# A change to a kernel

A Trainium2 kernel in Tile for eight cores. Each change is traced through the code before it is run; then its result is given, and at the end why.

## The inputs

From the reference program:

~~~python
kernel_name = 'mk_adaln_d1_jaxref_r8_ab5333'
~~~

The reference program's inputs, by name, type and shape, before any split over the cores:

~~~text
L0_attn_input_: bfloat16 [4, 512, 256]
L0_attn_in_proj_w: bfloat16 [2112, 256]
L0_attn_conv1d_weight: bfloat16 [1536, 1, 4]
L0_attn_conv1d_bias: bfloat16 [1536]
L0_attn_z_bias: bfloat16 [512]
L0_attn_D: bfloat16 [64]
L0_attn_out_proj_w: bfloat16 [256, 512]
L0_ffn_Wg1: bfloat16 [8, 256]
L0_ffn_Wg2: bfloat16 [8, 8]
L0_ffn_Wup: bfloat16 [8, 128, 256]
L0_ffn_bup: bfloat16 [8, 128]
L0_ffn_Wdown: bfloat16 [8, 256, 128]
L0_ffn_bdown: bfloat16 [8, 256]
L0_c: bfloat16 [4, 256]
L0_wmod: bfloat16 [256, 1536]
~~~

## The kernel

This version passes the check below.

~~~python
import contextlib
import numpy as np
import ml_dtypes
import concourse.bass as bass
from concourse import mybir
from concourse.kernels.custom_comms.operand import DstId, remote_transfer
from concourse.libnrt import PhysicalAddress, get_dma_mask_from_physical, logical_to_physical_core_id
F32 = mybir.dt.float32
BF = mybir.dt.bfloat16
ALU = mybir.AluOpType
ACT = mybir.ActivationFunctionType
RG = [list(range(8))]
P = 128
DT_CAP = 16.0
def input_shard_spec():
    return {
        "L0_attn_input_": ("core_a", ("core_b", "hbm"), None),
        "L0_c": ("core_a", None),
        "L0_attn_z_bias": (("core_a", "core_b", "hbm"),),
        "L0_attn_D": (("core_a", "core_b", "hbm"),),
        "L0_attn_out_proj_w": ("hbm", ("core_a", "core_b")),
        "L0_ffn_Wup": (("core_a", "core_b", "hbm"), None, None),
        "L0_ffn_Wdown": (("core_a", "core_b", "hbm"), None, None),
    }
(A0, B1, U, WB, WA, WC, ONE, NEG, MASKA, PERM, NCM) = (0, 4, 7, 8, 9, 10, 11, 12, 13, 14, 15)
(EA, EB, EU, ED, EWB, EWA, EWC, EX, NE) = (0, 4, 7, 8, 9, 10, 11, 12, 13)
def _const_mats():
    m = np.zeros((NCM, P, P), np.float32)
    t = np.arange(P)
    for i in range(4):
        for z in range(P):
            ref = 32 * (z // 32) + 8 * i + 3
            if z <= ref + 4:
                m[A0 + i, (t > z) & (t <= ref), z] = -1.0
                m[A0 + i, (t > ref) & (t <= z), z] = 1.0
    for j in range(1, 4):
        for z in range(32 * j):
            m[B1 + j - 1, (t > z) & (t < 32 * j), z] = -1.0
        m[NEG, j - 1, 32 * j:] = -1.0e4
    for s in range(P):
        m[WB, (t >= 32 * (s // 32)) & (t <= s), s] = -1.0
        m[WC, t <= s, s] = -1.0
        m[U, t > s, s] = -1.0
        m[MASKA, (t <= s) & (t // 32 == s // 32), s] = 1.0
        j, i, r = s // 32, (s // 8) % 4, s % 8
        q = 32 * i + 8 * j + r
        ref = 32 * j + 8 * i + 3
        m[WA, (t > ref) & (t <= s), q] = -1.0
        m[WA, (t > s) & (t <= ref), q] = 1.0
        m[PERM, q, s] = 1.0
    m[ONE] = -1.0
    return np.ascontiguousarray(m.transpose(1, 0, 2)).astype(ml_dtypes.bfloat16)
def _idents():
    i2 = np.concatenate([np.eye(P), np.tile(np.eye(64), (2, 1))], 1)
    return i2.astype(ml_dtypes.bfloat16)
def kernel(tc, ins, outs):
    nc = tc.nc
    out = outs[0]
    V, S_, T_, G_ = nc.vector, nc.scalar, nc.tensor, nc.gpsimd
    x_in = ins["L0_attn_input_"]
    w_in = ins["L0_attn_in_proj_w"]
    cm_d = nc.inline_tensor(_const_mats(), name="cmats")
    id_d = nc.inline_tensor(_idents(), name="idents")
    idf_d = nc.inline_tensor(np.eye(P, dtype=np.float32), name="idf")
    with contextlib.ExitStack() as st:
        wp = st.enter_context(tc.sbuf_pool(name="wp", bufs=1))
        sp = st.enter_context(tc.sbuf_pool(name="sp", bufs=2))
        pe_ = st.enter_context(tc.psum_pool(name="pe_", bufs=4))
        pl_ = st.enter_context(tc.psum_pool(name="pl_", bufs=4))
        def psb(name, dt=F32, late=False):
            pool = pl_ if late else pe_
            return pool.tile([P, 512 if dt == F32 else 1024], dt, name=name, tag="late" if late else "early")
        def w(shape, name, dt=BF):
            return wp.tile(shape, dt, name=name)
        xt = w([P, 2, 256], "xt")
        nc.sync.dma_start(out=xt[:], in_=x_in[:, :, :].rearrange("k s d -> s k d"))
        idt = w([P, 192], "idt")
        nc.sync.dma_start(out=idt[:], in_=id_d[:, :])
        c4 = w([4, P], "c4")
        nc.scalar.dma_start(out=c4[:], in_=ins["L0_c"][:, :].rearrange("k (t p) -> (k t) p", p=P))
        wmod = w([P, 2, 512], "wmod")
        wm_v = ins["L0_wmod"][:, :].rearrange("(t p) c -> p t c", p=P)
        nc.scalar.dma_start(out=wmod[:], in_=wm_v[:, :, 0:512])
        cm = w([P, NCM, P], "cm")
        nc.scalar.dma_start(out=cm[:], in_=cm_d[:, :, :])
        idb = idt[:, 0:128]
        pid = nc.sync.partition_id()
        wn = w([64, 4, 256], "wn")
        nc.sync.dma_start(out=wn[:], in_=w_in[0:2048, :].rearrange("(i r) d -> r i d", i=4)[bass.ds(pid * 64, 64)])
        wdtn = w([8, 256], "wdtn")
        nc.sync.dma_start(out=wdtn[:], in_=w_in[bass.ds(pid * 8 + 2048, 8), :])
        cw = w([64, 3, 5], "cw")
        cwv = ins["L0_attn_conv1d_weight"][:, :, :].rearrange("(i r) o k -> r i (o k)", i=3)
        cbv = ins["L0_attn_conv1d_bias"][0:1536].rearrange("(i r o) -> r i o", i=3, o=1)
        zbn = w([1, 64], "zbn")
        dbc = w([P, 8], "dbc")
        with nc.allow_non_contiguous_dma(reason="tiny"):
            nc.sync.dma_start(out=cw[:, :, 0:4], in_=cwv[bass.ds(pid * 64, 64)])
            nc.sync.dma_start(out=cw[:, :, 4:5], in_=cbv[bass.ds(pid * 64, 64)])
            nc.sync.dma_start(out=zbn[:], in_=ins["L0_attn_z_bias"][0:64].rearrange("(o c) -> o c", o=1))
            nc.sync.dma_start(out=dbc[:], in_=ins["L0_attn_D"][0:8].rearrange("(o h) -> o h", o=1).to_broadcast([P, 8]))
        wupn = w([P, 256], "wupn")
        wdnn = w([P, 2, P], "wdnn")
        won = w([P, P], "won")
        wg1 = w([8, 256], "wg1")
        wg2 = w([P, 8, 8], "wg2")
        bup = w([P, P], "bup")
        bdn = w([P, 256], "bdn")
        idf = w([P, P], "idf_s", F32)
        wmodB = w([P, 2, 1024], "wmodB")
        mhalf = w([P, 1], "mhalf", F32)
        G_.memset(mhalf[:], -0.5)
        def layernorm(dst, src, halves=1):
            bs = sp.tile([P, 6], F32, name="bs")
            mv = sp.tile([P, 2], F32, name="mv")
            V.bn_stats(out=bs[:], in_=src)
            V.bn_aggr(out=mv[:], in_=bs[:])
            rs = sp.tile([P, 1], F32, name="rs")
            ve = sp.tile([P, 1], F32, name="ve")
            V.tensor_scalar(out=ve[:], in0=mv[:, 1:2], scalar1=1e-5, scalar2=None, op0=ALU.add)
            pw_ = G_.tensor_tensor(out=rs[:], in0=ve[:], in1=mhalf[:], op=ALU.pow)
            n = 256 // halves
            for i in range(halves):
                V.tensor_scalar(out=dst[:, n * i:n * i + n], in0=src[:, n * i:n * i + n], scalar1=mv[:, 0:1], scalar2=rs[:],
                                op0=ALU.subtract, op1=ALU.mult)
            return pw_
        pcT = psb("pcT", BF)
        T_.transpose(pcT[:, 0:4], c4[:], idb[0:4, 0:4])
        scT = w([P, 2, 2], "scT")
        S_.activation(out=scT[:].rearrange("p t k -> p k t"), in_=pcT[:, 0:4].rearrange("p (k t) -> p k t", k=2), func=ACT.Silu)
        def mod_cols(wt, n, late=False):
            pm = psb("pmod", late=late)
            for t in range(n):
                for kt in range(2):
                    T_.matmul(pm[:, 2 * t:2 * t + 2], lhsT=wt[:, kt, 128 * t: 128 * t + 128], rhs=scT[:, kt, :],
                              start=kt == 0, stop=kt == 1)
            return pm[:, 0:2 * n].rearrange("p (t k) -> p t k", k=2), pm
        pm, _ = mod_cols(wmod, 4)
        sa = w([P, 2, 2], "sa", F32)
        ca = w([P, 2, 2], "ca", F32)
        S_.copy(out=sa[:], in_=pm[:, 0:2])
        S_.activation(out=ca[:], in_=pm[:, 2:4], func=ACT.Identity, bias=1.0)
        hA = []
        for k in range(2):
            xn = sp.tile([P, 256], BF, name="xn")
            pow1 = layernorm(xn[:], xt[:, k, :])
            pt = [psb(f"pt{t}", BF, late=t == 1) for t in range(2)]
            hm = w([P, 2, P], f"hm{k}")
            for t in range(2):
                T_.transpose(pt[t][:, 0:128], xn[:, 128 * t:128 * t + 128], idb)
            hm_v = V.tensor_scalar(out=hm[:, 0, :], in0=pt[0][:, 0:128], scalar1=ca[:, 0, k:k + 1], scalar2=sa[:, 0, k:k + 1], op0=ALU.mult, op1=ALU.add)
            S_.activation(out=hm[:, 1, :], in_=pt[1][:, 0:128], func=ACT.Identity, scale=ca[:, 1, k:k + 1], bias=sa[:, 1, k:k + 1])
            h = w([P, 8, 2, P], f"hA{k}")
            hA.append(h)
            with tc.collective(replica_groups=RG, shared_outs=[h[:]], sems=1, stream=f"h{k}") as cc:
                (recv,) = cc.sems
                inc = cc.remote_dma_broadcast_einops(h[:].rearrange("p r t s -> p r (t s)"), hm[:].rearrange("p t s -> p (t s)"),
                                                     remote_sem=recv, repeat="R p f -> S p R f")
                cc.wait_inc(recv, inc, acquire=[h[:]])
        one1 = w([P, 1], "one1", F32)
        S_.activation(out=one1[:], in_=hm[:, 1, 0:1], func=ACT.Softplus)
        ag1 = [i for i in nc.cur_bb.bb.instructions if isinstance(i, mybir.InstRemoteDMABroadcastHostgenTriggerAnt)][-1]
        gall = [w([P, 4, 256], f"gall{k}") for k in range(4)]
        pwm = psb("pwm")
        for i in range(7):
            T_.matmul(pwm[:, 0:128], lhsT=idb, rhs=idb, start=True, stop=True)
        pw = psb("pw", BF)
        pwv = pw[:, 0:528].rearrange("p (t c) -> p t c", t=2)
        for kt in range(2):
            for i, lo in ((1, 0), (0, 64), (2, 128), (3, 200)):
                T_.transpose(pwv[:, kt, lo:lo + 64], wn[:, i, 128 * kt:128 * kt + 128], idb[0:64, 0:64])
        for kt in range(2):
            T_.transpose(pwv[:, kt, 192:200], wdtn[:, 128 * kt:128 * kt + 128], idb[0:8, 0:8])
        WT = w([P, 2, 264], "WT")
        V.tensor_copy(out=WT[:, :, 0:200], in_=pwv[:, :, 0:200])
        V.tensor_copy(out=WT[:, :, 200:264].rearrange("p t (q h) -> p t h q", q=8), in_=pwv[:, :, 200:264].rearrange("p t (h q) -> p t h q", h=8))
        zbt = w([P, 72], "zbt")
        def late_memset(t, val=0.0):
            with tc.issue_after(pow1.ins):
                G_.memset(t, val)
        late_memset(zbt[:])
        with tc.issue_after(hm_v.ins):
            V.tensor_scalar(out=zbt[0:1, 8:72].rearrange("o (q h) -> o h q", q=8), in0=zbn[:].rearrange("o (h q) -> o h q", h=8),
                            scalar1=-1.0, scalar2=None, op0=ALU.mult)
        pcw = psb("pcw")
        for r in range(2):
            T_.matmul(pcw[64 * r:64 * r + 64, 0:15], lhsT=idb[0:64, 0:64], rhs=cw[:].rearrange("p i k -> p (i k)"), start=True, stop=True)
        cwf = w([P, 3, 5], "cwf", F32)
        V.tensor_copy(out=cwf[0:64, 0, :], in_=pcw[0:64, 5:10])
        V.tensor_copy(out=cwf[64:128, 0, :], in_=pcw[64:128, 0:5])
        V.tensor_copy(out=cwf[0:64, 1, :], in_=pcw[0:64, 0:5])
        V.tensor_copy(out=cwf[64:128, 1, :], in_=pcw[64:128, 5:10])
        V.tensor_copy(out=cwf[:, 2, :], in_=pcw[:, 10:15])
        dg = w([P, 2, 4, 64], "dg")
        for v in range(2):
            V.tensor_tensor(out=dg[:, v], in0=idt[:, 128:192].unsqueeze(1).to_broadcast([P, 4, 64]),
                            in1=cwf[:, 2 * v, 0:4].unsqueeze(2).to_broadcast([P, 4, 64]), op=ALU.mult)
        t1pre = [w([P, 2, 515], f"t1pre{k}") for k in range(2)]
        cpre = [w([P, 515], f"cpre{k}") for k in range(2)]
        for k in range(2):
            late_memset(t1pre[k][:, :, 0:3])
            late_memset(cpre[k][:, 0:3])
        zero = w([P, 512], "zero")
        late_memset(zero[:])
        dtt = w([P, 2, 8, 8], "dtt", F32)
        dtc = w([P, 128], "dtc")
        E = w([P, NE, 128], "E")
        al = w([P, 2, 8, 8], "al", F32)
        zs = [w([P, 8, 64], f"zs{k}", F32) for k in range(2)]
        szs = [w([P, 8, 64], f"sz{k}") for k in range(2)]
        def zdt(k):
            pzs = []
            for b in range(2):
                pz = psb("pz", late=True)
                pzv = pz[:, 0:288].rearrange("p (s c) -> p s c", s=4)
                for s in range(4):
                    for kt in range(2):
                        T_.matmul(pzv[:, s], lhsT=hA[k][:, 4 * b + s, kt, :], rhs=WT[:, kt, 192:264], start=s == 0 and kt == 0, stop=False,
                                  skip_group_check=True)
                T_.matmul(pzv, lhsT=cm[:, ONE, :], rhs=zbt[:].unsqueeze(1).to_broadcast([P, 4, 72]), start=False, stop=True, skip_group_check=True)
                V.tensor_copy(out=al[:, k, 4 * b:4 * b + 4, :], in_=pzv[:, :, 0:8])
                pzs.append(pzv)
            def zcopy(copy):
                for b in range(2):
                    copy(out=zs[k][:, 4 * b:4 * b + 4, :], in_=pzs[b][:, :, 8:72])
            return zcopy
        def proj_mm(k, a):
            h = hA[k]
            pp = psb("pp", late=k == 1 or a == 2)
            if a < 2:
                for kt in range(2):
                    T_.matmul(pp[:].rearrange("p (q s) -> p q s", q=4), lhsT=WT[:, kt, 0:128], rhs=h[:, 4 * a:4 * a + 4, kt, :],
                              start=kt == 0, stop=kt == 1)
                return lambda e: e(out=t1pre[k][:, a, 3:515], in_=pp[:])
            for kt in range(2):
                for a in range(2):
                    T_.matmul(pp[64 * a:64 * a + 64, :].rearrange("p (q s) -> p q s", q=4), lhsT=WT[:, kt, 128:192],
                              rhs=h[:, 4 * a:4 * a + 4, kt, :], start=kt == 0, stop=kt == 1)
            return lambda e: e(out=cpre[k][:, 3:515], in_=pp[:])
        st8 = {}
        chunks = (0, 1, 6, 7, 2, 3, 4, 5)
        pos = [chunks.index(i) for i in range(8)]
        def group(t, g):
            return t.rearrange("p (u s) c -> p u s c", s=2)[:, (slice(0, 4, 3), slice(1, 3))[g]]
        po_ = []
        def pool(f, *a):
            with tc.issue_after(po_[-1].ins):
                po_.append(f(*a))
        def warm(pt, n):
            for _ in range(n):
                T_.matmul(pt[:], lhsT=idb, rhs=zero[:], start=True, stop=True)
        def conv_mm(k):
            T1 = w([P, 2, 512], f"T1{k}")
            Cs = w([P, 512], f"Cs{k}")
            pc = [psb("pc") for _ in range(2)]
            st8[k] = dict(T1=T1, Cs=Cs, pc=pc)
            for a in range(2):
                for t in range(4):
                    for g in range(2):
                        lo = 256 * (a ^ g) + t
                        for r in range(2):
                            o = r ^ g
                            T_.matmul(pc[g][64 * o:64 * o + 64, 256 * a:256 * a + 256], lhsT=dg[64 * r:64 * r + 64, 0, t, :],
                                      rhs=t1pre[k][64 * r:64 * r + 64, a, lo:lo + 256], start=t == 0, stop=t == 3)
        def conv_c(k):
            pcc = [psb("pcc", late=k == 0) for _ in range(2)]
            for t in range(4):
                for a in range(2):
                    for g in range(2):
                        lo = 256 * (a ^ g) + t
                        T_.matmul(pcc[a][64 * g:64 * g + 64, 0:256], lhsT=dg[64 * a:64 * a + 64, 1, t, :],
                                  rhs=cpre[k][64 * a:64 * a + 64, lo:lo + 256], start=t == 0, stop=t == 3)
            st8[k].update(pcc=pcc)
        def conv_act(k, part):
            d = st8[k]
            if part < 2:
                S_.activation(out=d["T1"][:, part, :], in_=d["pc"][part][:], func=ACT.Silu, bias=cwf[:, part, 4:5])
            else:
                for a in range(2):
                    S_.activation(out=d["Cs"][:, 256 * a:256 * a + 256], in_=d["pcc"][a][:, 0:256], func=ACT.Silu, bias=cwf[:, 2, 4:5])
        def trans(k, a):
            T1 = st8[k]["T1"]
            if a == 0:
                st8[k].update(X=w([P, 8, 64], f"X{k}"), Bt=w([P, 8, 64], f"Bt{k}"))
            X, Bt = st8[k]["X"], st8[k]["Bt"]
            ptb = psb("ptb", BF)
            for q in range(4):
                T_.transpose(ptb[:, 128 * q:128 * q + 128], T1[:, a, 128 * q:128 * q + 128], idb)
            def evac():
                tbv = ptb[:, 0:512].rearrange("p (u s c) -> p u s c", u=2, s=2)
                xo, bo = (64, 0) if a == 0 else (0, 64)
                (V.tensor_copy if k == 0 else S_.copy)(out=group(X[:], a).rearrange("p u s (q h) -> p u s q h", q=8),
                                                       in_=tbv[:, :, :, xo:xo + 64].rearrange("p u s (h q) -> p u s q h", h=8))
                return lambda: S_.copy(out=group(Bt[:], a), in_=tbv[:, :, :, bo:bo + 64])
            return evac
        def gmm(k):
            T1, Cs = st8[k]["T1"], st8[k]["Cs"]
            GB = w([P, 8, P], f"GB{k}")
            pg = [psb("pg") for _ in range(2)]
            for q in range(4):
                for a in range(2):
                    cs, pr = slice(128 * q, 128 * q + 128), slice(64 * a, 64 * a + 64)
                    T_.matmul(pg[a][:, cs], lhsT=T1[pr, a, cs], rhs=Cs[pr, cs], start=True, stop=True)
            for a in range(2):
                S_.copy(out=GB[:, 4 * a:4 * a + 4, :], in_=pg[a][:].rearrange("p (q s) -> p q s", q=4))
            st8[k].update(GB=GB)
        def eh(k, v):
            return E[:, v, 64 * k:64 * k + 64].rearrange("p (s h) -> p s h", h=8)
        def xscale(k, lo, n, eng=None):
            X, XS = st8[k]["X"], st8[k]["XS"]
            Xv = X[:].rearrange("p s (q h) -> p s q h", q=8)
            o, i1 = XS[:, lo:lo + n], E[:, lo:lo + n, 64 * k:64 * k + 64]
            if n == 1:
                o, i1 = XS[:, lo].rearrange("p s (q h) -> p s q h", q=8), eh(k, lo).unsqueeze(2).to_broadcast([P, 8, 8, 8])
            else:
                o = o.rearrange("p v s (q h) -> p v s q h", q=8)
                i1 = i1.rearrange("p v (s h) -> p v s h", h=8).unsqueeze(3).to_broadcast([P, n, 8, 8, 8])
                Xv = Xv.unsqueeze(1).to_broadcast([P, n, 8, 8, 8])
            return (eng or V).tensor_tensor(out=o, in0=Xv, in1=i1, op=ALU.mult)
        def xstate(k):
            X = st8[k]["X"]
            st8[k]["XS"] = w([P, 9, 8, 64], f"XS{k}")
            XC2 = w([P, 2, 2, 64], f"XC2{k}")
            XC3 = w([P, 2, 64], f"XC3{k}")
            Xa = X[:].rearrange("p (a s) (q h) -> p a s q h", a=2, q=8)
            e2 = E[:, EX, 32 * k:32 * k + 32].rearrange("p (a s h) -> p a s h", a=2, h=8)
            e3 = E[:, EX, 64 + 16 * k:80 + 16 * k].rearrange("p (a h) -> p a h", h=8)
            XU = st8[k]["XS"][:, EU].rearrange("p (a s) (q h) -> p a s q h", a=2, q=8)
            e1 = eh(k, EU).rearrange("p (a s) h -> p a s h", a=2)
            pool(lambda: G_.tensor_tensor(out=XU[:, :, 0:3], in0=Xa[:, :, 0:3], in1=e1[:, :, 0:3].unsqueeze(3).to_broadcast([P, 2, 3, 8, 8]), op=ALU.mult))
            pool(lambda: G_.tensor_tensor(out=XC2[:].rearrange("p a s (q h) -> p a s q h", q=8), in0=Xa[:, :, 0:2],
                                          in1=e2.unsqueeze(3).to_broadcast([P, 2, 2, 8, 8]), op=ALU.mult))
            pool(lambda: G_.tensor_tensor(out=XC3[:].rearrange("p a (q h) -> p a q h", q=8), in0=Xa[:, :, 0], in1=e3.unsqueeze(2).to_broadcast([P, 2, 8, 8]), op=ALU.mult))
            pool(xscale, k, ED, 1, G_)
            st8[k].update(XC2=XC2, XC3=XC3)
        def states(k):
            d_ = st8[k]
            pS = psb("pS", late=True)
            for q in range(1, 4):
                for c in range(q):
                    for a in range(2):
                        d = q - c
                        rhs = (d_["XS"][:, EU, 4 * a + c, :], d_["XC2"][:, a, min(c, 1), :], d_["XC3"][:, a, :])[d - 1]
                        T_.matmul(pS[64 * (a ^ q // 2):64 * (a ^ q // 2) + 64, 64 * q - 64:64 * q], lhsT=d_["Bt"][:, 4 * a + c, :], rhs=rhs,
                                  start=c == 0, stop=c == q - 1)
            Sb = d_["Sb"] = w([P, 192], f"Sb{k}")
            return lambda: S_.copy(out=Sb[:], in_=pS[:, 0:192])
        def gmask(k):
            GB = st8[k]["GB"]
            GA = st8[k]["GA"] = w([P, 8, P], f"GA{k}")
            for a in range(2):
                V.tensor_tensor(out=GA[:, 4 * a:4 * a + 4, :].rearrange("p q (i j r) -> p q j i r", i=4, j=4),
                                in0=GB[:, 4 * a:4 * a + 4, :].rearrange("p q (j i r) -> p q j i r", j=4, i=4),
                                in1=cm[:, MASKA, :].rearrange("p (j i r) -> p j i r", j=4, i=4).unsqueeze(1).to_broadcast([P, 4, 4, 4, 8]), op=ALU.mult)
        def mm_C(k):
            Cs, Sb = st8[k]["Cs"], st8[k]["Sb"]
            pC = [psb("pC", late=True) for _ in range(2)]
            for i in range(3):
                for g in range(2):
                    c = ((1, 6, 7), (2, 3, 5))[g][i]
                    pr, lo, so = slice(64 * g, 64 * g + 64), 128 * (pos[c] - 4 * g), 64 * (c % 4) - 64
                    T_.matmul(pC[g][:, 64 * i:64 * i + 64], lhsT=Cs[pr, lo:lo + 128], rhs=Sb[pr, so:so + 64], start=True, stop=True)
            return pC
        def mm_A(k):
            GA, XS = st8[k]["GA"], st8[k]["XS"]
            pA = psb("pA", late=True)
            for s in range(8):
                for i in range(4):
                    T_.matmul(pA[32 * i:32 * i + 32, 64 * s:64 * s + 64], lhsT=GA[:, pos[s], 32 * i:32 * i + 32], rhs=XS[:, i, s, :], start=True, stop=True,
                              tile_position=(0, 32 * i))
            return pA
        def mm_B(k):
            GB, XS = st8[k]["GB"], st8[k]["XS"]
            pB = psb("pB", late=True)
            T_.matmul(pB[0:32, :], lhsT=GB[:, 0, 0:32], rhs=zero[:], start=True, stop=True, tile_position=(0, 0))
            for s in range(8):
                for j in range(1, 4):
                    T_.matmul(pB[32 * j:32 * j + 32, 64 * s:64 * s + 64], lhsT=GB[:, pos[s], 32 * j:32 * j + 32], rhs=XS[:, EB + j - 1, s, :],
                              start=True, stop=True, tile_position=(0, 32 * j))
            return pB
        def wscale(o, pin, e):
            n = e.shape[1]
            V.tensor_tensor(out=o.rearrange("p s (q h) -> p s q h", q=8), in0=pin.rearrange("p (s q h) -> p s q h", s=n, q=8),
                            in1=e.unsqueeze(2).to_broadcast([P, n, 8, 8]), op=ALU.mult)
        yall = []
        def mm_Y(k, ps, order):
            XS = st8[k]["XS"]
            pY = psb("pY", late=True)
            T_.matmul(pY[:], lhsT=idb, rhs=XS[:, ED].rearrange("p s c -> p (s c)"), start=True, stop=False)
            yield pY
            for n in order:
                last = n == order[-1]
                if n == "C":
                    YC = w([P, 2, 3, 64], f"YC{k}")
                    for g, lo, n, c in ((0, 0, 1, 1), (0, 64, 2, 6), (1, 0, 2, 2), (1, 128, 1, 5)):
                        wscale(YC[:, c // 4, c % 4 - 1:c % 4 - 1 + n], ps["C"][g][:, lo:lo + 64 * n], eh(k, EWC)[:, c:c + n])
                    for a in range(2):
                        T_.matmul(pY[:, 256 * a + 64:256 * a + 256], lhsT=idb, rhs=YC[:, a].rearrange("p s c -> p (s c)"), start=False, stop=last and a == 1)
                else:
                    Y = w([P, 8, 64], f"Y{n}{k}")
                    wscale(Y[:], ps[n][:], eh(k, EWA if n == "A" else EWB))
                    T_.matmul(pY[:], lhsT=cm[:, PERM, :] if n == "A" else idb, rhs=Y[:].rearrange("p s c -> p (s c)"), start=False, stop=last)
                yield
        def gate(k, pY):
            yg = w([P, 8, 64], f"yg{k}")
            V.tensor_tensor(out=yg[:].rearrange("p s (h q) -> p s q h", q=8), in0=pY[:].rearrange("p (s q h) -> p s q h", s=8, q=8),
                            in1=szs[k][:].rearrange("p s (q h) -> p s q h", q=8), op=ALU.mult)
            ya = w([P, 8, 64], f"ya{k}")
            yall.append(ya)
            with tc.collective(replica_groups=RG, shared_outs=[ya[:]], sems=1, stream=f"y{k}") as cc:
                (recv,) = cc.sems
                inc = cc.remote_dma_broadcast_einops(ya[:], yg[:].rearrange("p s c -> p (s c)"), remote_sem=recv, rearrange="R p (S c) -> S p R c")
                cc.wait_inc(recv, inc, acquire=[ya[:]])
        def decays():
            pe = {b: psb(f"pe{b}", late=b == 2) for b in (1, 0, 2)}
            T_.matmul(pe[1][:, 0:384], lhsT=cm[:, NEG, :], rhs=idb[:, 0:3].unsqueeze(2).to_broadcast([P, 3, 128]), start=True, stop=False,
                      skip_group_check=True)
            for v in range(3):
                T_.matmul(pe[1][:, 128 * v:128 * v + 128], lhsT=cm[:, B1 + v, :], rhs=dtc[:], start=False, stop=v == 2, skip_group_check=True)
            T_.matmul(pe[1][:, 384:512], lhsT=cm[:, U, :], rhs=dtc[:], start=True, stop=True)
            for v in range(4):
                T_.matmul(pe[0][:, 128 * v:128 * v + 128], lhsT=cm[:, A0 + v, :], rhs=dtc[:], start=True, stop=True)
            for v in range(3):
                T_.matmul(pe[2][:, 128 * v:128 * v + 128], lhsT=cm[:, WB + v, :], rhs=dtc[:], start=True, stop=True)
            dq = dtc[:].rearrange("p (b q h) -> p b q h", b=4, q=4)
            o2 = pe[2][:, 384:448].rearrange("p (b q h) -> p b q h", b=4, q=2)
            T_.matmul(o2, lhsT=cm[:, U, :], rhs=dq[:, :, 0:2], start=True, stop=False)
            T_.matmul(o2, lhsT=cm[:, ONE, :], rhs=dq[:, :, 1:3], start=False, stop=True)
            o3 = pe[2][:, 448:480].rearrange("p (b q h) -> p b q h", b=4, q=1)
            T_.matmul(o3, lhsT=cm[:, U, :], rhs=dq[:, :, 0:1], start=True, stop=False)
            T_.matmul(o3, lhsT=cm[:, ONE, :], rhs=dq[:, :, 1:2], start=False, stop=False)
            T_.matmul(o3, lhsT=cm[:, ONE, :], rhs=dq[:, :, 2:3], start=False, stop=True)
            Ef = E[:].rearrange("p v c -> p (v c)")
            for b, lo, n in ((1, EB, 512), (0, EA, 512), (2, EWB, 480)):
                S_.activation(out=Ef[:, 128 * lo:128 * lo + n], in_=pe[b][:, 0:n], func=ACT.Exp)
        wall = w([P, 8, 640], "wall")
        def shared_weights():
            wm = w([P, 640], "wm")
            pw2 = psb("pw2", BF, late=True)
            for t in range(2):
                T_.transpose(pw2[:, 128 * t:128 * t + 128], wupn[:, 128 * t:128 * t + 128], idb)
                T_.transpose(pw2[:, 256 + 128 * t:384 + 128 * t], wdnn[:, t, :], idb)
            T_.transpose(pw2[:, 512:640], won[:], idb)
            yield
            V.tensor_copy(out=wm[:], in_=pw2[:, 0:640])
            with tc.collective(replica_groups=RG, shared_outs=[wall[:]], sems=1, stream="w") as cc:
                (recv,) = cc.sems
                inc = cc.remote_dma_broadcast_einops(wall[:], wm[:], remote_sem=recv, repeat="R p f -> S p R f")
                cc.wait_inc(recv, inc, acquire=[wall[:]])
        with tc.issue_after(ag1):
            nc.gpsimd.dma_start(out=wupn[:], in_=ins["L0_ffn_Wup"][0, :, :])
            nc.gpsimd.dma_start(out=wdnn[:], in_=ins["L0_ffn_Wdown"][0, :, :].rearrange("(t p) h -> p t h", p=P))
            nc.gpsimd.dma_start(out=won[:], in_=ins["L0_attn_out_proj_w"][:, :])
            nc.gpsimd.dma_start(out=wmodB[:], in_=wm_v[:, :, 512:1536])
        for k in range(4):
            with tc.issue_after(ag1):
                G_.memset(gall[k][:], 0.0)
        late_memset(bdn[:])
        late_memset(bup[:])
        scps = []
        for k in range(2):
            scp = w([P, P], f"scp{k}")
            late_memset(scp[:])
            scps.append(scp)
        nc.sync.dma_start(out=wg1[:], in_=ins["L0_ffn_Wg1"][:, :])
        nc.sync.dma_start(out=wg2[:].rearrange("p j i -> p (j i)"),
                          in_=ins["L0_ffn_Wg2"][:, :].rearrange("j (o i) -> o (j i)", o=1).to_broadcast([P, 64]))
        nc.sync.dma_start(out=bup[0:8, :], in_=ins["L0_ffn_bup"][:, :])
        nc.sync.dma_start(out=bdn[0:8, :], in_=ins["L0_ffn_bdown"][:, :])
        nc.sync.dma_start(out=idf[:], in_=idf_d[:, :])
        mw = w([P, 32], "mw", F32)
        mods = mw[:, 0:16].rearrange("p (t k) -> p t k", k=2)
        sb_ = mods[:, 2:4]
        cb_ = w([P, 2, 2], "cb_", F32)
        gc = w([P, 2, 2, 2], "gc")
        gates = [w([P, 512], f"gt{k}") for k in range(2)]
        wdS = w([P, 9, 256], "wdS")
        woS = [w([P, 4, 256], f"woS{k}") for k in range(2)]
        def mods_mm():
            _, pmt = mod_cols(wmodB, 8, True)
            for t in range(2):
                T_.matmul(pmt[:, 16 + 8 * t:24 + 8 * t], lhsT=wg1[:, 128 * t:128 * t + 128], rhs=idb[0:8, 0:8], start=True, stop=True)
            yield
            V.tensor_copy(out=mw[:], in_=pmt[:, 0:32])
            G_.tensor_scalar(out=cb_[:], in0=mods[:, 4:6], scalar1=1.0, scalar2=None, op0=ALU.add)
            yield
            gm = w([P, 2, 2, 2], "gm", F32)
            sg = w([P, 2, 2, 2], "sg", F32)
            mg = mods.rearrange("p (g t) k -> p g t k", t=2)[:, 0:4:3]
            V.tensor_scalar(out=sg[:], in0=mg, scalar1=0.0, scalar2=-0.5, op0=ALU.is_ge, op1=ALU.add)
            V.scalar_tensor_tensor(out=gm[:], in0=mg, scalar=-1.0, in1=mg, op0=ALU.mult, op1=ALU.max)
            V.scalar_tensor_tensor(out=gc[:], in0=gm[:], scalar=0.25, in1=sg[:], op0=ALU.max, op1=ALU.mult)
        def gate_mm(k):
            pgt = psb("pgt")
            for g in range(4):
                T_.matmul(pgt[:, 128 * g:128 * g + 128], lhsT=gc[:, g // 2, g % 2, k:k + 1].to_broadcast([P, P]), rhs=idb, start=True, stop=True)
            return lambda: S_.activation(out=gates[k][:], in_=pgt[:], func=ACT.Copy, scale=2.0)
        def wd_scale(q):
            gb = gates[1][:, 256:512]
            if q == 4:
                return G_.tensor_tensor(out=wdS[:, 8, :], in0=bdn[:], in1=gb, op=ALU.mult)
            sl = slice(2 * q, 2 * q + 2)
            return G_.tensor_tensor(out=wdS[:, sl, :], in0=wall[:, sl, 256:512], in1=gb.unsqueeze(1).to_broadcast([P, 2, 256]), op=ALU.mult)
        def wo_scale(k, lo, n, e):
            return e.tensor_tensor(out=woS[k][:, lo:lo + n].rearrange("p t (r o) -> p t r o", r=2),
                                   in0=wall[:, 2 * lo:2 * lo + 2 * n, 512:640].rearrange("p (t r) o -> p t r o", r=2),
                                   in1=gates[k][:, 0:256].rearrange("p (r o) -> p r o", r=2).unsqueeze(1).to_broadcast([P, n, 2, 128]), op=ALU.mult)
        obs = []
        def ffn(k):
            f = {}
            def psf(name, dt=F32):
                return psb(name, dt, late=k == 1)
            def s_x():
                f["po"] = psf("po")
                T_.matmul(f["po"][:, 0:256], lhsT=idb, rhs=xt[:, k, :], start=True, stop=False)
            def s_yt():
                ya = yall[k][:].rearrange("p r c -> p (r c)")
                yT = f["yT"] = sp.tile([P, 512], BF, name="yT")
                for i in range(2):
                    pyt = psf("pyt", BF)
                    for t in range(2):
                        T_.transpose(pyt[:, 128 * t:128 * t + 128], ya[:, 256 * i + 128 * t:256 * i + 128 * t + 128], idb)
                    (V.tensor_copy if (k, i) == (1, 1) else S_.copy)(out=yT[:, 256 * i:256 * i + 256], in_=pyt[:, 0:256])
            def s_po():
                for t in range(4):
                    T_.matmul(f["po"][:, 0:256], lhsT=f["yT"][:, 128 * t:128 * t + 128], rhs=woS[k][:, t, :], start=False, stop=t == 3)
            def s_ln():
                x1 = f["po"][:, 0:256]
                bs = sp.tile([P, 6], F32, name="bs")
                mv = f["mv"] = sp.tile([P, 2], F32, name="mv")
                V.bn_stats(out=bs[:], in_=x1)
                V.bn_aggr(out=mv[:], in_=bs[:])
                rs = f["rs"] = sp.tile([P, 1], F32, name="rs")
                ve = sp.tile([P, 1], F32, name="ve")
                V.tensor_scalar(out=ve[:], in0=mv[:, 1:2], scalar1=1e-5, scalar2=None, op0=ALU.add)
                po_.append(G_.tensor_tensor(out=rs[:], in0=ve[:], in1=mhalf[:], op=ALU.pow))
                x1s = f["x1s"] = sp.tile([P, 256], F32, name="x1s")
                S_.copy(out=x1s[:], in_=x1)
            def s_h2():
                mv, rs, x1s = f["mv"], f["rs"], f["x1s"]
                h2 = f["h2"] = sp.tile([P, 256], F32, name="h2")
                nm = sp.tile([P, 1], F32, name="nm")
                V.tensor_scalar(out=nm[:], in0=mv[:, 0:1], scalar1=rs[:], scalar2=-1.0, op0=ALU.mult, op1=ALU.mult)
                V.tensor_scalar(out=h2[:, 0:128], in0=x1s[:, 0:128], scalar1=mv[:, 0:1], scalar2=rs[:], op0=ALU.subtract, op1=ALU.mult)
                S_.activation(out=h2[:, 128:256], in_=x1s[:, 128:256], func=ACT.Identity, scale=rs[:], bias=nm[:])
            def s_ph():
                ph = f["ph"] = [psf("ph") for _ in range(2)]
                if k == 0:
                    warm(ph[0], 4)
            def s_ht():
                ph = f["ph"]
                for t in range(2):
                    T_.transpose(ph[t][:, 0:128], f["h2"][:, 128 * t:128 * t + 128], idf[:])
            def s_hm():
                ph = f["ph"]
                hf = f["hf"] = sp.tile([P, 2, P], F32, name="hf")
                V.tensor_scalar(out=hf[:, 0, :], in0=ph[0][:, 0:128], scalar1=cb_[:, 0, k:k + 1], scalar2=sb_[:, 0, k:k + 1], op0=ALU.mult, op1=ALU.add)
                S_.activation(out=hf[:, 1, :], in_=ph[1][:, 0:128], func=ACT.Identity, scale=cb_[:, 1, k:k + 1], bias=sb_[:, 1, k:k + 1])
            def s_hb():
                hf = f["hf"]
                hb = f["hb"] = sp.tile([P, 2, P], BF, name="hb")
                V.tensor_copy(out=hb[:, 0, :], in_=hf[:, 0, :])
                V.tensor_copy(out=hb[:, 1, :], in_=hf[:, 1, :])
            def s_pl():
                pl = psb("pl")
                for t in range(2):
                    T_.matmul(pl[:, 0:8], lhsT=f["hf"][:, t, :], rhs=mw[:, 16 + 8 * t:24 + 8 * t], start=t == 0, stop=t == 1)
                lt = f["lt"] = sp.tile([P, 8], F32, name="lt")
                S_.activation(out=lt[:], in_=pl[:, 0:8], func=ACT.Tanh)
            def s_ub():
                f["pu"] = [psf("pu") for _ in range(2)]
                f["hu"] = sp.tile([P, 8, P], BF, name="hu")
                for half in range(2):
                    T_.matmul(f["pu"][half][:].rearrange("p (e s) -> p e s", e=4), lhsT=bup[:],
                              rhs=idb[:, 4 * half:4 * half + 4].unsqueeze(2).to_broadcast([P, 4, P]), start=True, stop=False, skip_group_check=True)
            def s_up(half):
                def go():
                    for e in range(4):
                        for kt in range(2):
                            T_.matmul(f["pu"][half][:, 128 * e:128 * e + 128], lhsT=wall[:, 4 * half + e, 128 * kt:128 * kt + 128], rhs=f["hb"][:, kt, :],
                                      start=False, stop=e == 3 and kt == 1, skip_group_check=True)
                return go
            def s_hu(half):
                def go():
                    S_.activation(out=f["hu"][:, 4 * half:4 * half + 4, :], in_=f["pu"][half][:].rearrange("p (e s) -> p e s", e=4), func=ACT.Silu)
                return go
            def s_top():
                pr = sp.tile([P, 8, 8], F32, name="pr")
                V.tensor_tensor(out=pr[:], in0=f["lt"][:].unsqueeze(1).to_broadcast([P, 8, 8]), in1=wg2[:], op=ALU.mult)
                lg = sp.tile([P, 8], F32, name="lg")
                V.tensor_reduce(out=lg[:], in_=pr[:], axis=mybir.AxisListType.X, op=ALU.add)
                mx = sp.tile([P, 8], F32, name="mx")
                V.max(out=mx[:], in_=lg[:])
                f.update(lg=lg, mx=mx)
            def s_mk():
                lg, mx = f["lg"], f["mx"]
                nb = f["nb"] = sp.tile([P, 1], F32, name="nb")
                V.tensor_scalar(out=nb[:], in0=mx[:, 0:1], scalar1=mx[:, 1:2], scalar2=-0.5, op0=ALU.add, op1=ALU.mult)
                mk = f["mk"] = sp.tile([P, 8], F32, name="mk")
                V.tensor_scalar(out=mk[:], in0=lg[:], scalar1=mx[:, 1:2], scalar2=0.5, op0=ALU.is_ge, op1=ALU.mult)
            def s_th():
                th = f["th"] = sp.tile([P, 8], F32, name="th")
                S_.activation(out=th[:], in_=f["lg"][:], func=ACT.Tanh, bias=f["nb"][:])
            def s_sc():
                V.scalar_tensor_tensor(out=scps[k][:, 0:8], in0=f["th"][:], scalar=1.0, in1=f["mk"][:], op0=ALU.add, op1=ALU.mult)
            def s_bc():
                scp = scps[k]
                pbc = f["pbc"] = [psf("pbc") for _ in range(2)]
                for e in (4, 5, 6, 7, 0, 1, 2, 3):
                    T_.matmul(pbc[e // 4][:, 128 * (e % 4):128 * (e % 4) + 128], lhsT=scp[:, e:e + 1].to_broadcast([P, P]), rhs=idb, start=True, stop=True)
                pst = psf("pst")
                T_.matmul(pst[:, 0:128], lhsT=scp[:], rhs=idb, start=True, stop=True)
                f["pst"] = pst
                f["hs"] = sp.tile([P, 8, P], BF, name="hs")
            def s_bcc():
                bc = f["bc"] = sp.tile([P, 512], BF, name="bc")
                S_.copy(out=bc[:], in_=f["pbc"][1][:])
            def s_bct():
                sct = f["sct"] = sp.tile([P, P], BF, name="sct")
                S_.copy(out=sct[:], in_=f["pst"][:, 0:128])
            def hs_(lo, n, b):
                hsl = slice(lo, lo + n)
                V.tensor_tensor(out=f["hs"][:, hsl, :], in0=b.rearrange("p (e s) -> p e s", e=n), in1=f["hu"][:, hsl, :], op=ALU.mult)
            def s_hsa():
                hs_(0, 2, f["pbc"][0][:, 0:256])
            def s_hsm():
                hs_(2, 2, f["pbc"][0][:, 256:512])
            def s_hsb():
                hs_(4, 4, f["bc"][:])
            def dn_(es):
                for e in es:
                    wd = wdS[:, e, :] if k == 1 else bdn[:] if e == 8 else wall[:, e, 256:512]
                    T_.matmul(f["pd"][:, 0:256], lhsT=f["sct"][:] if e == 8 else f["hs"][:, e, :], rhs=wd, start=e == 0, stop=e == 7)
            def s_dna():
                f["pd"] = psf("pd")
                dn_((0, 1, 2, 3, 8))
            def s_dnb():
                dn_((4, 5, 6, 7))
            def s_out():
                ob = w([P, 256], f"ob{k}")
                down = f["pd"][:, 0:256]
                if k == 0:
                    gated = sp.tile([P, 256], F32, name="gated")
                    V.tensor_tensor(out=gated[:], in0=down, in1=gates[0][:, 256:512], op=ALU.mult)
                    down = gated[:]
                V.tensor_tensor(out=ob[:], in0=down, in1=f["x1s"][:], op=ALU.add)
                obs.append(ob)
            return dict(x=s_x, yt=s_yt, po=s_po, ln=s_ln, h2=s_h2, ht=s_ht, hm=s_hm, pl=s_pl, ub=s_ub, upa=s_up(0), upb=s_up(1), hua=s_hu(0), hub=s_hu(1), ph=s_ph, ta=s_top, mk=s_mk, th=s_th, hb=s_hb,
                        bcb=s_bcc, bct=s_bct,
                        tb=s_sc, bc=s_bc, hsa=s_hsa, hsm=s_hsm, hsb=s_hsb, dna=s_dna, dnb=s_dnb, out=s_out)
        ET = mybir.EngineType
        with tc.manual_schedule(engines={ET.PE, ET.Activation, ET.DVE}):
            pwm = psb("pwm")
            for i in range(3):
                T_.matmul(pwm[:], lhsT=idb, rhs=wmod[:, 0, :], start=True, stop=True)
            z0 = zdt(0)
            z0(S_.copy)
            e00 = proj_mm(0, 0)
            e00(V.tensor_copy)
            e01 = proj_mm(0, 1)
            e01(S_.copy)
            z1 = zdt(1)
            S_.activation(out=dtt[:].rearrange("p k s h -> p (k s h)"), in_=al[:].rearrange("p k s h -> p (k s h)"), func=ACT.Softplus)
            e02 = proj_mm(0, 2)
            sw = shared_weights()
            next(sw)
            V.tensor_scalar(out=dtc[:], in0=dtt[:].rearrange("p k s h -> p (k s h)"), scalar1=DT_CAP, scalar2=None, op0=ALU.min)
            z1(V.tensor_copy)
            e02(V.tensor_copy)
            decays()
            for _ in sw:
                pass
            e10 = proj_mm(1, 0)
            e11 = proj_mm(1, 1)
            rd = w([P, 16, 8], "rd", F32)
            e10(V.tensor_copy)
            e11(V.tensor_copy)
            V.reciprocal(out=rd[:], in_=dtt[:].rearrange("p k s h -> p (k s) h"))
            po_.append(G_.tensor_tensor(out=E[:, ED, :].rearrange("p (s h) -> p s h", h=8), in0=dbc[:].unsqueeze(1).to_broadcast([P, 16, 8]),
                                        in1=rd[:], op=ALU.mult))
            conv_mm(0)
            conv_c(0)
            conv_act(0, 0)
            conv_act(0, 1)
            md = mods_mm()
            next(md)
            for _ in md:
                pass
            xa, xb = trans(0, 0), trans(0, 1)
            e12 = proj_mm(1, 2)
            ba, bb = xa(), xb()
            conv_act(0, 2)
            ba()
            bb()
            e12(S_.copy)
            xstate(0)
            xscale(0, EA, 4)
            gmm(0)
            xscale(0, EB, 3)
            gmask(0)
            conv_mm(1)
            conv_c(1)
            g0 = gate_mm(0)
            conv_act(1, 0)
            g0()
            conv_act(1, 1)
            pool(wo_scale, 0, 0, 4, G_)
            p0, p1 = {}, {}
            p0["B"] = mm_B(0)
            sb0 = states(0)
            sb0()
            xa = trans(1, 0)
            p0["A"] = mm_A(0)
            xb = trans(1, 1)
            p0["C"] = mm_C(0)
            ba, bb = xa(), xb()
            S_.activation(out=szs[0][:], in_=zs[0][:], func=ACT.Silu)
            Y0 = mm_Y(0, p0, "BAC")
            pY0 = next(Y0)
            next(Y0)
            next(Y0)
            conv_act(1, 2)
            ba()
            bb()
            xstate(1)
            next(Y0)
            gmm(1)
            xscale(1, EA, 4)
            gate(0, pY0)
            xscale(1, EB, 3)
            sb1 = states(1)
            sb1()
            st = {}
            order = ("g1 z1 B1 C1 wo1 wd0 x0 ga1 yt0 A1 Yx YB YC YA po0 ph0 gate1 ln0 wd1 x1 yt1 h20 po1 ht0 ln1 hm0 hb0 wd2 wd3 wd4 ub0 ub1 ph1 pl0 h21 upa0 ta0 ht1"
                     " upb0 hm1 hua0 mk0 hb1 th0 pl1 tb0 hub0 upa1 ta1 bc0 mk1 hua1 th1 upb1 hsa0 tb1 bcb0 hsm0 bc1 hub1 bct0 hsb0 dna0 dnb0 bcb1 bct1 hsa1 hsm1 hsb1 dna1 out0 dnb1 out1").split()
            Y1 = mm_Y(1, p1, "BCA")
            steps = {n + "1": (lambda n=n, g=g: p1.update({n: g(1)})) for n, g in (("C", mm_C), ("A", mm_A), ("B", mm_B))}
            steps.update({"Y" + n: lambda: next(Y1) for n in "CAB"})
            steps.update({"Yx": lambda: st.update(Y=next(Y1)), "gate1": lambda: gate(1, st["Y"]), "wo1": lambda: pool(wo_scale, 1, 0, 4, G_),
                          "ga1": lambda: gmask(1), "z1": lambda: S_.activation(out=szs[1][:], in_=zs[1][:], func=ACT.Silu),
                          "g1": lambda: gate_mm(1)()})
            steps.update({f"wd{q}": lambda q=q: pool(wd_scale, q) for q in range(5)})
            for k in range(2):
                steps.update({n + str(k): g for n, g in ffn(k).items()})
            for n in order:
                steps[n]()
        with tc.collective(replica_groups=RG, shared_outs=[g[:] for g in gall], sems=4, stream="o") as cc:
            for arm in tc.SwitchCoreId([ET.Pool]):
                rank = arm.logical % 8
                phys = [logical_to_physical_core_id(arm.logical - rank + r, arm.node_id_4, trn_type="TRN2") for r in range(8)]
                root = PhysicalAddress.from_phys(phys[0])
                masks = [get_dma_mask_from_physical(p, phys[0]) for p in phys]
                for k in range(2):
                    cc.remote_dma_fused([remote_transfer(dst_ids=[DstId(rid=root.rid, pnc=root.pnc)], dma_engine_mask=masks[rank],
                                                         remote_sem=cc.sems[2 * k + rank // 4].sem, src=obs[k][:], dst=gall[2 * k + rank // 4][:, rank % 4, :])])
                if rank == 0:
                    for k in range(2):
                        for a in range(2):
                            cc.wait_inc(cc.sems[2 * k + a], sum(bin(m).count("1") for m in masks[4 * a:4 * a + 4]), acquire=[gall[2 * k + a][:]])
        for k in range(2):
            ov = out[:, :, :].rearrange("(a k) (q s) d -> k s a q d", k=2, q=4)[k]
            nc.sync.dma_start(out=ov[:, 0], in_=gall[2 * k][:])
            (nc.sync, nc.scalar)[k].dma_start(out=ov[:, 1], in_=gall[2 * k + 1][:])
~~~

## The check

Each version is built for the chip and then run in the instruction-level simulator with its race detector on. The run must end, and the outputs must be finite and agree with the reference within bounds. A version can fail by a data race, a semaphore race, a deadlock, NaN or inf, wrong values, a read of memory that it has not written, or a refusal by the build. The simulator fills memory that was never written with NaN and refuses most reads of bytes that still belong to an earlier tile. Tile gives a tile its slot at its first write; tiles of one tag take their slots in the order in which the code first writes them, while other ready work may be reordered; a deadlock over slots is found when the kernel is built.

## Change 1, to the kernel above

~~~diff
--- before.py
+++ after.py
@@ -65,11 +65,18 @@
     with contextlib.ExitStack() as st:
         wp = st.enter_context(tc.sbuf_pool(name="wp", bufs=1))
         sp = st.enter_context(tc.sbuf_pool(name="sp", bufs=2))
-        pe_ = st.enter_context(tc.psum_pool(name="pe_", bufs=4))
-        pl_ = st.enter_context(tc.psum_pool(name="pl_", bufs=4))
-        def psb(name, dt=F32, late=False):
-            pool = pl_ if late else pe_
-            return pool.tile([P, 512 if dt == F32 else 1024], dt, name=name, tag="late" if late else "early")
+        ps0 = contextlib.ExitStack()
+        pools = [ps0.enter_context(tc.psum_pool(name=f"ps{i}", bufs=4)) for i in range(2)]
+        turn, last = [0, 0], {}
+        def psb(name, dt=F32, late=False, bank=None):
+            shape = [P, 512 if dt == F32 else 1024]
+            if len(pools) == 2:
+                return pools[late].tile(shape, dt, name=name, tag="any")
+            if bank is None:
+                bank = 4 * late + turn[late] % 4
+                turn[late] += 1
+            last[name] = bank
+            return pools[0].tile(shape, dt, name=name, tag=f"bank{bank}")
         def w(shape, name, dt=BF):
             return wp.tile(shape, dt, name=name)
         xt = w([P, 2, 256], "xt")
@@ -283,7 +290,7 @@
             if a == 0:
                 st8[k].update(X=w([P, 8, 64], f"X{k}"), Bt=w([P, 8, 64], f"Bt{k}"))
             X, Bt = st8[k]["X"], st8[k]["Bt"]
-            ptb = psb("ptb", BF)
+            ptb = psb("ptb", BF, bank=last["pgt"] if (k, a) == (1, 1) else None)
             for q in range(4):
                 T_.transpose(ptb[:, 128 * q:128 * q + 128], T1[:, a, 128 * q:128 * q + 128], idb)
             def evac():
@@ -508,8 +515,10 @@
         obs = []
         def ffn(k):
             f = {}
+            banks = {"po": "0", "pyt": "12", "ph": ("30", "20")[k], "pu": ("12", "31")[k], "pl": "32"[k], "pbc": ("30", "02")[k], "pst": "13"[k], "pd": "21"[k]}
             def psf(name, dt=F32):
-                return psb(name, dt, late=k == 1)
+                bank, banks[name] = banks[name][0], banks[name][1:]
+                return psb(name, dt, bank=4 * k + int(bank))
             def s_x():
                 f["po"] = psf("po")
                 T_.matmul(f["po"][:, 0:256], lhsT=idb, rhs=xt[:, k, :], start=True, stop=False)
@@ -526,16 +535,17 @@
                     T_.matmul(f["po"][:, 0:256], lhsT=f["yT"][:, 128 * t:128 * t + 128], rhs=woS[k][:, t, :], start=False, stop=t == 3)
             def s_ln():
                 x1 = f["po"][:, 0:256]
-                bs = sp.tile([P, 6], F32, name="bs")
+                bs = f["bs"] = sp.tile([P, 6], F32, name="bs")
+                V.bn_stats(out=bs[:], in_=x1)
+                x1s = f["x1s"] = sp.tile([P, 256], F32, name="x1s")
+                S_.copy(out=x1s[:], in_=x1)
+            def s_rs():
                 mv = f["mv"] = sp.tile([P, 2], F32, name="mv")
-                V.bn_stats(out=bs[:], in_=x1)
-                V.bn_aggr(out=mv[:], in_=bs[:])
+                V.bn_aggr(out=mv[:], in_=f["bs"][:])
                 rs = f["rs"] = sp.tile([P, 1], F32, name="rs")
                 ve = sp.tile([P, 1], F32, name="ve")
                 V.tensor_scalar(out=ve[:], in0=mv[:, 1:2], scalar1=1e-5, scalar2=None, op0=ALU.add)
                 po_.append(G_.tensor_tensor(out=rs[:], in0=ve[:], in1=mhalf[:], op=ALU.pow))
-                x1s = f["x1s"] = sp.tile([P, 256], F32, name="x1s")
-                S_.copy(out=x1s[:], in_=x1)
             def s_h2():
                 mv, rs, x1s = f["mv"], f["rs"], f["x1s"]
                 h2 = f["h2"] = sp.tile([P, 256], F32, name="h2")
@@ -545,8 +555,7 @@
                 S_.activation(out=h2[:, 128:256], in_=x1s[:, 128:256], func=ACT.Identity, scale=rs[:], bias=nm[:])
             def s_ph():
                 ph = f["ph"] = [psf("ph") for _ in range(2)]
-                if k == 0:
-                    warm(ph[0], 4)
+                warm(ph[0], 2)
             def s_ht():
                 ph = f["ph"]
                 for t in range(2):
@@ -562,7 +571,7 @@
                 V.tensor_copy(out=hb[:, 0, :], in_=hf[:, 0, :])
                 V.tensor_copy(out=hb[:, 1, :], in_=hf[:, 1, :])
             def s_pl():
-                pl = psb("pl")
+                pl = psf("pl")
                 for t in range(2):
                     T_.matmul(pl[:, 0:8], lhsT=f["hf"][:, t, :], rhs=mw[:, 16 + 8 * t:24 + 8 * t], start=t == 0, stop=t == 1)
                 lt = f["lt"] = sp.tile([P, 8], F32, name="lt")
@@ -645,10 +654,12 @@
                     down = gated[:]
                 V.tensor_tensor(out=ob[:], in0=down, in1=f["x1s"][:], op=ALU.add)
                 obs.append(ob)
-            return dict(x=s_x, yt=s_yt, po=s_po, ln=s_ln, h2=s_h2, ht=s_ht, hm=s_hm, pl=s_pl, ub=s_ub, upa=s_up(0), upb=s_up(1), hua=s_hu(0), hub=s_hu(1), ph=s_ph, ta=s_top, mk=s_mk, th=s_th, hb=s_hb,
+            return dict(x=s_x, yt=s_yt, po=s_po, ln=s_ln, rs=s_rs, h2=s_h2, ht=s_ht, hm=s_hm, pl=s_pl, ub=s_ub, upa=s_up(0), upb=s_up(1), hua=s_hu(0), hub=s_hu(1), ph=s_ph, ta=s_top, mk=s_mk, th=s_th, hb=s_hb,
                         bcb=s_bcc, bct=s_bct,
                         tb=s_sc, bc=s_bc, hsa=s_hsa, hsm=s_hsm, hsb=s_hsb, dna=s_dna, dnb=s_dnb, out=s_out)
         ET = mybir.EngineType
+        ps0.close()
+        pools[:] = [st.enter_context(tc.psum_pool(name="ps", bufs=1))]
         with tc.manual_schedule(engines={ET.PE, ET.Activation, ET.DVE}):
             pwm = psb("pwm")
             for i in range(3):
@@ -731,8 +742,8 @@
             sb1 = states(1)
             sb1()
             st = {}
-            order = ("g1 z1 B1 C1 wo1 wd0 x0 ga1 yt0 A1 Yx YB YC YA po0 ph0 gate1 ln0 wd1 x1 yt1 h20 po1 ht0 ln1 hm0 hb0 wd2 wd3 wd4 ub0 ub1 ph1 pl0 h21 upa0 ta0 ht1"
-                     " upb0 hm1 hua0 mk0 hb1 th0 pl1 tb0 hub0 upa1 ta1 bc0 mk1 hua1 th1 upb1 hsa0 tb1 bcb0 hsm0 bc1 hub1 bct0 hsb0 dna0 dnb0 bcb1 bct1 hsa1 hsm1 hsb1 dna1 out0 dnb1 out1").split()
+            order = ("g1 z1 B1 C1 wo1 wd0 x0 ga1 yt0 A1 Yx YB YC YA po0 ub0 ph0 gate1 ln0 rs0 wd1 x1 h20 yt1 ht0 po1 ph1 hm0 ln1 hb0 pl0 rs1 wd2 wd3 wd4 upa0 ub1 ta0 hua0 h21 upb0"
+                     " mk0 ht1 th0 tb0 hm1 hub0 bc0 hb1 hsa0 bcb0 pl1 hsm0 bct0 upa1 ta1 hsb0 hua1 mk1 dna0 upb1 th1 tb1 bc1 hub1 bcb1 bct1 dnb0 hsa1 hsm1 hsb1 out0 dna1 dnb1 out1").split()
             Y1 = mm_Y(1, p1, "BCA")
             steps = {n + "1": (lambda n=n, g=g: p1.update({n: g(1)})) for n, g in (("C", mm_C), ("A", mm_A), ("B", mm_B))}
             steps.update({"Y" + n: lambda: next(Y1) for n in "CAB"})
~~~

### Trace

1. The diff, hunk by hunk.
 - `psb`: two PSUM pools, "ps0" and "ps1", used until `ps0.close()`. After that comes one pool with tags `bank0` to `bank7`, chosen by `turn` or by `bank=`, and `last` records the choice.
 - `trans`: the (1,1) tile takes the bank of `pgt`.
 - `psf`: takes digits from `banks`, offset by 4*k.
 - `s_ln`: split into `s_ln` and `s_rs`, with `bs` passed through `f`.
 - `s_ph`: two warm matmuls for both k.
 - `s_pl`: uses `psf`.
 - The dict gains `rs`; the old pools close and the new pool opens before `manual_schedule`.
 - `order`: the FFN steps are reordered.

2. Pools and space. Tiles are [P,512] F32 or [P,1024] BF, both 2048 bytes, which is one bank. Old: 2 x 4 = 8 banks. New: 8 tags x 1 buffer = 8 banks, all of PSUM. Does any old tile outlive `ps0.close()`? `pcT`, `pmod`, `pt`, `pw` and `pcw` are all read above it (`scT`, `sa`/`ca`, `hm`, `WT`, `cwf`), and the first `pwm` has no reader. None is named afterwards; only handles to SBUF remain. `pools[:] =` mutates the list that `psb` sees, and `pools[late]` takes a bool index.

3. Early banks by hand (`turn[0]`).
 - pwm 0, pp00 1, pp01 2, pe1 3, pe0 0, pc 1 and 2, ptb00 3, ptb01 0.
 - pg 1 and 2, conv_mm(1) pc 3 and 0, conv_c(1) pcc 1 and 2, pgt 3, ptb10 0, ptb11 explicit 3.
 - gmm(1) pg 1 and 2, pgt(1) 3.
 
 Is each previous reader emitted before the new write? Yes, except pgt on bank 3. Its matmuls come on PE before `conv_act(1, 0)`, which reads pc[0]. That read is on ACT, ahead of `g0()`, and needs only conv_mm(1), already earlier on PE. PE waits for ACT and ACT does not wait back, so no cycle forms.

4. ptb11 uses `last["pgt"]`, which is 3 after `gate_mm(0)` ran. The reader `g0()` is emitted before `trans(1, 1)`. Taking ptb11 by name leaves `turn[0]` at 17, so gmm(1) lands on banks 1 and 2, where `conv_act(1, 2)` has already read pcc.

5. Late banks (`turn[1]`).
 - pz 4, 5, 6, 7; pp02 4; pw2 5; pe2 6; pp10 7; pp11 4; pcc 5 and 6; pmod 7; pp12 4.
 - pB 5, pS 6, pA 7, pC 4 and 5, pY 6, pS(1) 7, pB(1) 4, pC(1) 5 and 6, pA(1) 7, pY(1) 4.
 
 Early ones: pp02 follows `z0`. pw2 is read when `sw` is drained, before pcc. pe2 follows `z1(V.tensor_copy)`. pmod follows `e10`.

6. Does mm_C(0) deadlock? pC[1] takes bank 5 while pB(0) is still unread; its reader is `wscale(Y[:], ps["B"])`, emitted later on DVE. That DVE instruction needs pB, finished earlier on PE, and E. The DVE work ahead of it (`xscale`, `gmask(0)`) depends on earlier work only. `xa()`/`xb()` run on ACT for k=1 and read transposes placed ahead of mm_C on PE. So DVE reaches the read and bank 5 frees. Then pY(0) takes bank 6 after `sb0()`.

7. Yx asks the same question: pY(1) on bank 4 waits for pB(1), read by YB on DVE. The DVE items before it are `ga1` and earlier ones, and none needs Yx. The YB scaling touches pB and E, not pY; only its PE matmul needs pY. No cycle. pC(1) on bank 6 needs `gate(0, pY0)`, which is emitted earlier.

8. FFN k=0 banks: po 0, pyt 1 and 2, pu 1 and 2, ph 3 and 0, pl 3, pbc 3 and 0, pst 1, pd 2. The number of digits equals the number of calls for every name.
 - x0 on bank 0: ptb10 read by `ba`.
 - yt0 on 1 and 2: pg copied.
 - ub0 on 1 and 2: pyt copied in yt0.
 - ph[0] on 3: pgt(1) read in `g1`.
 - ph[1] on 0 is declared at ph0 while po is live, but its first write is ht0, after ln0's `bn_stats` and `x1s` copy. warm touches ph[0] only.
 - pl0 comes after hm0; bc0 on 3 and 0 comes after pl0's Tanh and hm0; pst on 1 after hua0; dna0 on 2 after hub0.

9. FFN k=1 banks: po 4, pyt 5 and 6, ph 6 and 4, pu 7 and 5, pl 6, pbc 4 and 6, pst 7, pd 5.
 - x1 after gate1's read of pY on 4; yt1 after YC on 5 and 6; ph1's warm on 6 after the V copy of pyt[1]; ht1's ph[1] on 4 after ln1.
 - ub1 on 7 and 5 after YA and the ACT copy of pyt[0].
 - pl1 after hm1; bc1 on 4 and 6 after hm1 and pl1's Tanh; pst on 7 after hua1; dna1 on 5 after hub1.

10. Accumulation. ub0 now opens pu far ahead of upa0. Could another `start=True` in that bank clear its bits, as the Trainium skill's PSUM page describes, the clear covering the whole bank over the written quadrants? Banks 1 and 2 hold no other tile until pst and pd, after hua0 and hub0. For k=1, banks 7 and 5 are likewise single-owner. warm and the transposes share ph, but each transpose starts afresh over columns 0:128, the only ones read.

11. Data order in `order`. rs follows ln and precedes h2 for both k, so `f["bs"]`, `f["mv"]`, `f["rs"]` and `f["x1s"]` exist. ta, mk, th, tb and bc follow in that order; hsa and hsm precede dna; bct precedes dna; hsb needs hub and bcb, both earlier. wd0 to wd4 precede dna1. out0 precedes out1, so `obs` keeps its order. Every step occurs once.

12. Pool engine. `po_` now gets the pow in rs0 and rs1; wd1 and wd2 chain behind them as intended. PE's yt1, ahead of ht0, waits for the y1 gather, which needs gate1 of every core. gate1 lies before ln0 on DVE, so it depends on nothing after yt1. The pow needs DVE work after gate1 only. No loop.

13. Operands. The moved statistics keep their engines: `bn_stats` reads PSUM on DVE, pow on GpSimd reads SBUF only. The sp tags still have one tile per k, within two buffers.

14. Weighing. The riskiest access is pC[1] of mm_C(0) on bank 5 while pB is unread; the `wscale` for "B", free of later PE work, closes it. The pool hand-over is the remaining unknown. No fault was found, so the forecast is that the version builds and agrees with the reference.

Verdict before the run: it passes the check (chance of passing: 88 in 100).

### Result

The version passed the check.

## Why change 1 passed

A near version deadlocked:

~~~text
concourse.bass_interp.DeadlockException: Deadlock detected!
Tile ptb_681 (needed by I-682, InstMatmult from kernel.py::290) is waiting for a slot of tag 'bank0' of pool 'ps' (bufs=1); all of that tag's slots are held by pcc_573.
If the tiles on a line above must be live at the same time, raise bufs= for their tag or give some of them another tag.
Core 0, ins I-683, InstMatmult from kernel.py::290 deadlocked waiting for instruction I-682, InstMatmult from kernel.py::290 to start in instruction I-683
Core 0, ins I-684, InstMatmult from kernel.py::290 deadlocked waiting for instruction I-683, InstMatmult from kernel.py::290 to start in instruction I-684
[cut]
~~~

From that version to this one (the hunks that bear on the fault; 3 others are left out):

~~~diff
--- before.py
+++ after.py
@@ -66,11 +66,16 @@
         wp = st.enter_context(tc.sbuf_pool(name="wp", bufs=1))
         sp = st.enter_context(tc.sbuf_pool(name="sp", bufs=2))
-        ps = st.enter_context(tc.psum_pool(name="ps", bufs=1))
-        turn = [0, 0]
+        ps0 = contextlib.ExitStack()
+        pools = [ps0.enter_context(tc.psum_pool(name=f"ps{i}", bufs=4)) for i in range(2)]
+        turn, last = [0, 0], {}
         def psb(name, dt=F32, late=False, bank=None):
+            shape = [P, 512 if dt == F32 else 1024]
+            if len(pools) == 2:
+                return pools[late].tile(shape, dt, name=name, tag="any")
             if bank is None:
                 bank = 4 * late + turn[late] % 4
                 turn[late] += 1
-            return ps.tile([P, 512 if dt == F32 else 1024], dt, name=name, tag=f"bank{bank}")
+            last[name] = bank
+            return pools[0].tile(shape, dt, name=name, tag=f"bank{bank}")
         def w(shape, name, dt=BF):
             return wp.tile(shape, dt, name=name)
@@ -286,5 +291,5 @@
                 st8[k].update(X=w([P, 8, 64], f"X{k}"), Bt=w([P, 8, 64], f"Bt{k}"))
             X, Bt = st8[k]["X"], st8[k]["Bt"]
-            ptb = psb("ptb", BF)
+            ptb = psb("ptb", BF, bank=last["pgt"] if (k, a) == (1, 1) else None)
             for q in range(4):
                 T_.transpose(ptb[:, 128 * q:128 * q + 128], T1[:, a, 128 * q:128 * q + 128], idb)
~~~

The tightest place is `trans(1, 1)`. On ACT, `xa()` and `xb()` copy the two `ptb` tiles, and only afterwards does `conv_act(1, 2)` read the two `pcc` tiles of `conv_c(1)`. If the second `ptb` shares a bank with a `pcc`, its transposes wait for `conv_act(1, 2)`, which sits on ACT behind `xb()`, which waits for those transposes.

Plain rotation gives that collision. With four early banks the sequence is `pc`, `pc`, `pcc`, `pcc`, `pgt`, `ptb`, `ptb`, so the last falls four after `pcc[0]`. The near version counted seven early tiles before the manual part (`pcT`, `pmod`, two `pt0`, `pwm`, `pw`, `pcw`), so that bank is 0, and the message says a `ptb` waits for 'bank0' held by `pcc_573` (that pair: `conv_c(0)` takes its `pcc` tiles from the late banks, so a `pcc` on bank 0 is one of `conv_c(1)`, and of the four `ptb` tiles only the last counts to bank 0). Here the numbering restarts, and the collision would be on bank 1.

The line `bank=last["pgt"] if (k, a) == (1, 1) else None` puts the tile on bank 3 instead. Its previous reader, `g0()`, precedes `trans(1, 1)` and does not need it. The rule, from the message and code: with `bufs=1`, a tag's holder must be released by an instruction not queued behind a user of the waiting tile.

The trace in hindsight. The forecast was right. Step 4 decided it: `ptb11` on bank 3 after `g0()`. It did not spell out that plain rotation would have met the unread `pcc` on bank 1; step 14 instead ranked `pC[1]` on bank 5 as riskiest, whose closure in step 6 also holds. The bank recounts in steps 3 to 9 stand, including 17 turns after `ptb10`.

Step 13 is false in "The sp tags still have one tile per k": `bs`, `mv`, `rs` and `ve` are also made by `layernorm`, so each name has four tiles over two buffers; the earlier two are read long before.

The pass settles step 14's doubt about the pool hand-over for the builder and simulator. A chip run is not run.

To carry over. When PSUM tiles are moved to one-buffer bank tags by rotation, check for each tile whether the previous holder's reader sits, in its engine's order, behind a reader of the new tile.
